# Two gated cross-attention layers, each followed by a mixture-of-experts feed-forward

A Trainium2 kernel in raw Bass, and a series of changes to it. Each change is traced through the code, then its result is given.

The kernel runs as a series of blocks in which each engine has its own instruction stream, and named semaphores order the streams inside a block. The first block loads the inputs, projects queries, keys and values with split-precision matmuls, quantises them, and splits the quantised queries and keys into three bf16 parts held in slots of `q_rows` and `k_rows`. The Tensor engine then transposes those slots head by head into PSUM banks 6 and 7, and the Scalar and Vector engines share the copies into `kstack` and `qstack` according to `STACK_ON_ACT`. Later blocks compute softmax attention, the output projection, expert routing and the expert feed-forward, with a second attention and expert layer after the first. Expert weights pass through a ring of four buffers, and each reuse of a buffer within a layer waits on a semaphore count.

## The inputs

The reference program's inputs, by name, type and shape:

~~~text
x: float32 [4, 256, 256]
ctx_2048: float32 [4, 256, 256]
g_xattn: float32 [2]
g_ffn: float32 [2]
L0_xattn_Wq: float32 [256, 256]
L0_xattn_bq: float32 [256]
L0_xattn_Wkv: float32 [256, 512]
L0_xattn_bkv: float32 [512]
L0_xattn_Wp: float32 [256, 256]
L0_xattn_bp: float32 [256]
L0_ffn_router_weight: float32 [32, 256]
L0_ffn_e_bias: float32 [32]
L0_ffn_Wg: float32 [32, 176, 256]
L0_ffn_Wu: float32 [32, 176, 256]
L0_ffn_Wd: float32 [32, 256, 176]
L0_ffn_sWg: float32 [352, 256]
L0_ffn_sWu: float32 [352, 256]
L0_ffn_sWd: float32 [256, 352]
L1_ffn_gate_w: float32 [256, 32]
L1_ffn_wg: float32 [32, 256, 96]
L1_ffn_wu: float32 [32, 256, 96]
L1_ffn_wd: float32 [32, 96, 256]
L1_ffn_sg: float32 [256, 192]
L1_ffn_su: float32 [256, 192]
L1_ffn_sd: float32 [192, 256]
~~~

## The kernel

This version passes the check below. Parts that the changes do not touch are left out, as marked.

~~~python
from contextlib import ExitStack
import concourse.bass as bass
from concourse import mybir
F32 = mybir.dt.float32
F32R = mybir.dt.float32r
F16 = mybir.dt.float16
BF16 = mybir.dt.bfloat16
ALU = mybir.AluOpType
ACT = mybir.ActivationFunctionType
AX = mybir.AxisListType
P = 128
T = 1024
NT = T // P
D = 256
KD = D // P
BANK = 512
NH = T // BANK
HEADS0, HD0 = 16, 16
Q_PARTS = (0, 0, 0, 1, 1, 1, 2, 2)
K_PARTS = (0, 1, 2, 0, 1, 2, 0, 1)
PAIRS = len(Q_PARTS)
assert PAIRS * HD0 == P
K_SLOTS = 5
ROUND = 1.5 * 2.0 ** 23
LIFT = 1024.0
QMAX, PMAX = 127.0, 255.0
SMIN = 1e-8
BATCH, SEQ = 4, 256
HEADS1, HD1 = 8, 32
EXPERTS = 32
ROWS = P // EXPERTS
GROUPS, GTOP = 8, 4
BIG = 3.0e38
EPS = 1e-5
RING = 4
class Chain:
    def __init__(self, engine, done):
        self.engine, self.done, self.count = engine, done, 0
# ... lines 39 to 42 left out
def build(nc, a, dbg=None):
    ctx = ExitStack()
    with ctx:
        def sb(name, shape, dt=F32, stack=ctx):
            return stack.enter_context(nc.sbuf_tensor(name, shape, dt))
        def sem(name):
            return ctx.enter_context(nc.semaphore(name))
        psum = ctx.enter_context(nc.psum_tensor("psum", [P, 8, BANK], F32))
        def bank(b, n=1):
            return psum[:, b:b + n, :].rearrange("p b n -> p (b n)")
        def bank16(b, dt):
            return bank(b).bitcast(dt)
        x = sb("x", [P, NT, D])
        xn = sb("xn", [P, NT, D])
# ... lines 57 to 59 left out
        actT_lo = sb("actT_lo", [P, KD, T], F32R)
        wp_raw = sb("wp_raw", [P, KD, D])
        wp_hi = sb("wp_hi", [P, KD, D], F32R)
        wp_lo = sb("wp_lo", [P, KD, D], F32R)
        rw_raw = sb("rw_raw", [P, 2, KD, EXPERTS])
        rw_hi = sb("rw_hi", [P, 2, KD, EXPERTS], F32R)
        rw_lo = sb("rw_lo", [P, 2, KD, EXPERTS], F32R)
        bp_b = sb("bp_b", [P, D])
        eb_b = sb("eb_b", [P, EXPERTS])
# ... lines 69 to 72 left out
        identb = sb("identb", [P, P], BF16)
        sv = sb("sv", [P, KD])
        out_scale = sb("out_scale", [P, KD])
        v16 = sb("v16", [P, NT, D], BF16)
        osb = sb("osb", [P, NT, D])
# ... lines 78 to 81 left out
        comb_p = sb("comb_p", [P, T])
        qstack = sb("qstack", [P, HEADS0, T], BF16)
        kstack = sb("kstack", [P, HEADS0, T], BF16)
        kflat = kstack[:, :, :].rearrange("p a n -> p (a n)")
        qflat = qstack[:, :, :].rearrange("p a n -> p (a n)")
        at = {"k": 0, "q": 0}
        def in_stack(which, n, dt):
            size = n * (2 if dt == F32 else 1)
            at[which] += size
            return (kflat if which == "k" else qflat)[:, at[which] - size:at[which]].bitcast(dt)
        wkv_raw = in_stack("k", KD * 2 * D, F32).rearrange("p (k n) -> p k n", k=KD)
        wq_raw = in_stack("k", KD * D, F32).rearrange("p (k n) -> p k n", k=KD)
        vT = in_stack("q", KD * T, F32).rearrange("p (k t) -> p k t", k=KD)
        viT = in_stack("q", KD * T, BF16).rearrange("p (k t) -> p k t", k=KD)
        k_rows = in_stack("q", NT * HEADS0 * K_SLOTS * HD0, BF16).rearrange("p (x r d) -> p x r d", r=K_SLOTS, d=HD0)
        assert max(at.values()) <= HEADS0 * T
        with ExitStack() as prep:
            wq_hi = sb("wq_hi", [P, KD, D], F32R, prep)
# ... lines 100 to 106 left out
            tok2 = sb("tok2", [P, NT, D], F32, prep)
            q_rows = sb("q_rows", [P, NT * HEADS0, PAIRS, HD0], BF16, prep)
            amax = sb("amax", [P, NT * HEADS0], F32, prep)
            step_of = sb("step_of", [P, NT * HEADS0], F32, prep)
            inv = sb("inv", [P, NT * HEADS0], F32, prep)
            vmax = sb("vmax", [P, KD], F32, prep)
            vinv = sb("vinv", [P, KD], F32, prep)
        e = sb("e", [P, 2, T])
        p16 = sb("p16", [P, 2, T], F16)
        pT = sb("pT", [P, 2, NT, P], BF16)
        nmax = sb("nmax", [P, 2])
        esum = sb("esum", [P, HEADS0, NT])
        rden = sb("rden", [P, 2, NT])
        wraw = sb("wraw", [P, RING, 3 * D])
# ... lines 121 to 127 left out
        def view(which, n):
            space, at = (kspace, taken["k"]) if which == "k" else (qspace, taken["q"])
            taken[which] = at + n
            return space[:, at:at + n]
        s_g = view("k", T)
        u_c = view("k", T)
# ... lines 134 to 157 left out
        def mm3(pe, out, l_hi, l_lo, r_hi, r_lo, start=True, stop=True, **kw):
            pe.matmul(out, l_hi, r_hi, start=start, stop=False, **kw)
            pe.matmul(out, l_hi, r_lo, start=False, stop=False, **kw)
            return pe.matmul(out, l_lo, r_hi, start=False, stop=stop, **kw)
        def norm_stats(dve, step, src, done):
            for t in range(NT):
                step(dve.bn_stats(stats[:, t, :], src[:, t, :])) if t == NT - 1 else \
                    dve.bn_stats(stats[:, t, :], src[:, t, :])
            for t in range(NT):
                last = dve.bn_aggr(mv[:, t, :], stats[:, t, :])
            last.then_inc(done, 1)
        def norm_rstd(pool, step, stats_ready, done):
            pool.wait_ge(stats_ready, 1)
            step(pool.tensor_scalar(rstd[:, :], mv[:, :, 1], 1.0, EPS, ALU.mult, ALU.add))
            pool.tensor_tensor(rstd[:, :], rstd[:, :], half[:, :], ALU.pow).then_inc(done, 1)
        def norm_apply(dve, rstd_ready, done):
            dve.wait_ge(rstd_ready, 1)
            for t in range(NT):
                dve.tensor_scalar(xn[:, t, :], x[:, t, :], mv[:, t, 0:1], rstd[:, t:t + 1],
                                  ALU.subtract, ALU.mult).then_inc(done, 1)
        c1 = {n: sem("c1_" + n) for n in (
            "dve", "pool", "act", "ident", "wkv_hi", "wkv_lo", "wq_hi", "wq_lo", "ctx_hi", "ctx_lo", "stats",
            "rstd", "xn", "k_ps", "k_sb", "v_ps", "v_sb", "x_ps", "x_hi", "x_lo", "q_ps", "q_sb",
            "k_hat", "k_high", "k_rest", "k_mid", "k_low", "k_rows", "q_hat", "q_high", "q_rest", "q_mid", "q_low",
            "q_rows", "st_ps", "st_a", "st_d", "vi", "vt_ps", "v16", "late")}
        FIRST_ACT, FIRST_DVE = 7, 13
        STACK_ON_ACT = [i < FIRST_ACT or i >= FIRST_DVE and i % 5 in (0, 2) for i in range(2 * HEADS0)]
        def stack_copied(i):
            mine = STACK_ON_ACT[i]
            return c1["st_a" if mine else "st_d"], sum(1 for v in STACK_ON_ACT[:i + 1] if v == mine)
        by_head = "p t (h d) -> p (t h) d"
        tokh = tok[:, :, :].rearrange(by_head, h=HEADS0)
        tokh2 = tok2[:, :, :].rearrange(by_head, h=HEADS0)
        def over_dims(v):
            return v.unsqueeze(2).to_broadcast([P, NT * HEADS0, HD0])
        def stack_out(copy, i):
            dst = (kstack, qstack)[i // HEADS0]
            return copy(dst[:, i % HEADS0, :], bank16(6 + i % 2, BF16))
        with nc.Block() as block:
            @block.sync
            def _(sp):
                for k in range(KD):
                    sp.dma_start(ctxT[:, k, :], a["ctxT"][k * P:(k + 1) * P, :]).then_inc(ld["ctxT"], 16)
                sp.dma_start(x[:, :, :], a["x"].rearrange("(n p) d -> p n d", p=P)).then_inc(ld["x"], 16)
                sp.dma_start(wq_raw, a["Wq"].rearrange("(k p) n -> p k n", p=P)).then_inc(ld["wq"], 16)
                sp.dma_start(ctok[:, :, :], a["ctx"].rearrange("(n p) d -> p n d", p=P)).then_inc(ld["ctok"], 16)
                sp.dma_start(wp_raw[:, :, :], a["Wp"].rearrange("(k p) n -> p k n", p=P)).then_inc(ld["wp"], 16)
                sp.dma_start(rw_raw[:, :, :, :], a["rw"].rearrange("l (k p) n -> p l k n", p=P)).then_inc(ld["rw"], 16)
            @block.gpsimd
            def _(pool):
                step = Chain(pool, c1["pool"])
                pool.memset(half[:, :], -0.5)
                step(pool.memset(ident[:, :], 0.0))
                step(pool.affine_select(out=ident[:, :], in_=ident[:, :], compare_op=ALU.not_equal, fill=1.0,
                                        base=0, pattern=[[-1, P]], channel_multiplier=1))
                pool.tensor_copy(ident16[:, :], ident[:, :]).then_inc(c1["ident"], 1)
                pool.tensor_copy(identb[:, :], ident[:, :]).then_inc(c1["ident"], 1)
                pool.wait_ge(c1["wkv_hi"], 1)
                pool.tensor_tensor(wkv_lo[:, :, :], wkv_raw, wkv_hi[:, :, :].bitcast(F32),
                                   ALU.subtract).then_inc(c1["wkv_lo"], 1)
                norm_rstd(pool, step, c1["stats"], c1["rstd"])
                pool.wait_ge(c1["wq_hi"], 1)
                pool.tensor_tensor(wq_lo[:, :, :], wq_raw, wq_hi[:, :, :].bitcast(F32),
                                   ALU.subtract).then_inc(c1["wq_lo"], 1)
                pool.wait_ge(c1["late"], 2)
                pool.tensor_tensor(wp_lo[:, :, :], wp_raw[:, :, :], wp_hi[:, :, :].bitcast(F32), ALU.subtract)
                pool.tensor_tensor(rw_lo[:, :, :, :], rw_raw[:, :, :, :], rw_hi[:, :, :, :].bitcast(F32), ALU.subtract)
            @block.scalar
            def _(act):
                act.dma_start(wkv_raw, a["Wkv"].rearrange("(k p) n -> p k n", p=P)).then_inc(ld["wkv"], 16)
                act.dma_start(bk_b[:, :], a["bk"].partition_broadcast(P)).then_inc(ld["b"], 16)
                act.dma_start(bv_c[:, :], a["bv"]).then_inc(ld["b"], 16)
                act.dma_start(bq_b[:, :], a["bq"].partition_broadcast(P)).then_inc(ld["b"], 16)
                act.dma_start(bp_b[:, :], a["bp"].partition_broadcast(P)).then_inc(ld["b"], 16)
                act.dma_start(eb_b[:, :], a["e_bias"].partition_broadcast(P)).then_inc(ld["b"], 16)
                act.dma_start(gates[:, 0:2], a["g_xattn"].partition_broadcast(P)).then_inc(ld["g"], 16)
                act.dma_start(gates[:, 2:4], a["g_ffn"].partition_broadcast(P)).then_inc(ld["g"], 16)
                act.wait_ge(ld["wkv"], 16)
                act.activation(wkv_hi[:, :, :], wkv_raw, ACT.Copy).then_inc(c1["wkv_hi"], 1)
                act.wait_ge(ld["ctxT"], 32)
                for k in range(KD):
                    act.activation(actT_hi[:, k, :], ctxT[:, k, :], ACT.Copy).then_inc(c1["ctx_hi"], 1)
                act.wait_ge(ld["wq"], 16)
                act.activation(wq_hi[:, :, :], wq_raw, ACT.Copy).then_inc(c1["wq_hi"], 1)
                act.wait_ge(ld["g"], 32)
                act.activation(tgate[:, :], gates[:, :], ACT.Tanh)
                act.wait_ge(ld["b"], 80)
                for c in range(KD):
                    for n in range(NH):
                        u = c * NH + n
                        act.wait_ge(c1["v_ps"], u + 1)
                        act.activation(vT[:, c, n * BANK:(n + 1) * BANK], bank(2 + u % 2), ACT.Identity,
                                       bias=bv_c[:, c:c + 1]).then_inc(c1["v_sb"], 1)
                for k in range(KD):
                    for n in range(NH):
                        u = k * NH + n
                        act.wait_ge(c1["x_ps"], u + 1)
                        act.activation(actT_hi[:, k, n * BANK:(n + 1) * BANK], bank(4 + u % 2),
                                       ACT.Copy).then_inc(c1["x_hi"], 1)
                act.wait_ge(c1["k_hat"], 1)
                act.activation(k_rows[:, :, 0, :], tokh, ACT.Copy).then_inc(c1["k_high"], 1)
                act.wait_ge(ld["wp"], 16)
                act.activation(wp_hi[:, :, :], wp_raw[:, :, :], ACT.Copy).then_inc(c1["late"], 1)
                act.wait_ge(ld["rw"], 16)
                act.activation(rw_hi[:, :, :, :], rw_raw[:, :, :, :], ACT.Copy).then_inc(c1["late"], 1)
                act.wait_ge(c1["k_rest"], 1)
                act.activation(k_rows[:, :, 1, :], tokh2, ACT.Copy).then_inc(c1["k_mid"], 1)
                def stacks(first, last):
                    for i in range(first, last):
                        if STACK_ON_ACT[i]:
                            act.wait_ge(c1["st_ps"], i + 1)
                            stack_out(lambda o, p_: act.activation(o, p_, ACT.Copy), i).then_inc(c1["st_a"], 1)
                stacks(0, FIRST_ACT)
                act.wait_ge(c1["q_hat"], 1)
                act.activation(q_rows[:, :, 0, :], tokh, ACT.Copy).then_inc(c1["q_high"], 1)
                act.wait_ge(c1["q_rest"], 1)
                act.activation(q_rows[:, :, 3, :], tokh2, ACT.Copy).then_inc(c1["q_mid"], 1)
                stacks(FIRST_ACT, 2 * HEADS0)
            @block.vector
            def _(dve):
                step = Chain(dve, c1["dve"])
                for k in range(KD):
                    dve.wait_ge(c1["ctx_hi"], k + 1)
                    dve.tensor_tensor(actT_lo[:, k, :], ctxT[:, k, :], actT_hi[:, k, :].bitcast(F32),
                                      ALU.subtract).then_inc(c1["ctx_lo"], 1)
                dve.wait_ge(ld["x"], 16)
                norm_stats(dve, step, x, c1["stats"])
                dve.wait_ge(ld["b"], 80)
                def evacuate(u, ps, sb_, bias_b):
                    dve.wait_ge(ps, u + 1)
                    dve.tensor_tensor(tok[:, 2 * u:2 * u + 2, :],
                                      bank(u % 2).rearrange("p (t n) -> p t n", t=2),
                                      bias_b[:, :].unsqueeze(1).to_broadcast([P, 2, D]),
                                      ALU.add).then_inc(sb_, 1)
                def quantize(scale, name):
                    step(dve.tensor_reduce(amax[:, :], tokh, AX.X, ALU.max, apply_absolute_value=True))
                    if scale != 1.0:
                        step(dve.tensor_scalar(amax[:, :], amax[:, :], scale, None, ALU.mult))
                    step(dve.tensor_scalar(step_of[:, :], amax[:, :], 1.0 / QMAX, SMIN, ALU.mult, ALU.max))
                    step(dve.reciprocal(inv[:, :], step_of[:, :]))
                    if scale != 1.0:
                        step(dve.tensor_scalar(inv[:, :], inv[:, :], scale, None, ALU.mult))
                    step(dve.tensor_tensor(tokh2, tokh, over_dims(inv[:, :]), ALU.mult))
                    step(dve.tensor_scalar(tokh2, tokh2, ROUND, ROUND, ALU.add, ALU.subtract))
                    dve.tensor_tensor(tokh, tokh2, over_dims(step_of[:, :]), ALU.mult).then_inc(c1[name + "_hat"], 1)
                def repeat(rows, slots, src):
                    for slot in slots:
                        last = dve.tensor_copy(rows[:, :, slot, :], rows[:, :, src, :])
                    return last
                def rest(rows, again, name):
                    dve.wait_ge(c1[name + "_high"], 1)
                    dve.tensor_tensor(tokh2, tokh, rows[:, :, 0, :], ALU.subtract).then_inc(c1[name + "_rest"], 1)
                    repeat(rows, again, 0)
                def lowest(rows, mid, again, low, name):
                    dve.wait_ge(c1[name + "_mid"], 1)
                    dve.tensor_tensor(rows[:, :, low, :], tokh2, rows[:, :, mid, :],
                                      ALU.subtract).then_inc(c1[name + "_low"], 1)
                    repeat(rows, again, mid).then_inc(c1[name + "_rows"], 1)
                for u in range(2):
                    evacuate(u, c1["k_ps"], c1["k_sb"], bk_b)
                norm_apply(dve, c1["rstd"], c1["xn"])
                for u in range(2, NT // 2):
                    evacuate(u, c1["k_ps"], c1["k_sb"], bk_b)
                dve.wait_ge(c1["k_sb"], NT // 2)
                for k in range(KD):
                    for n in range(NH):
                        u = k * NH + n
                        dve.wait_ge(c1["x_hi"], u + 1)
                        cut = slice(n * BANK, (n + 1) * BANK)
                        dve.tensor_tensor(actT_lo[:, k, cut], bank(4 + u % 2), actT_hi[:, k, cut].bitcast(F32),
                                          ALU.subtract).then_inc(c1["x_lo"], 1)
                quantize(1.0, "k")
                dve.wait_ge(c1["v_sb"], KD * NH)
                step(dve.tensor_reduce(vmax[:, :], vT, AX.X, ALU.max, apply_absolute_value=True))
                rest(k_rows, (3,), "k")
                step(dve.tensor_scalar(sv[:, :], vmax[:, :], 1.0 / QMAX, SMIN, ALU.mult, ALU.max))
                step(dve.reciprocal(vinv[:, :], sv[:, :]))
                for c in range(KD):
                    last = dve.tensor_scalar(vT[:, c, :], vT[:, c, :], vinv[:, c:c + 1], ROUND, ALU.mult, ALU.add)
                step(last)
                lowest(k_rows, 1, (4,), 2, "k")
                dve.tensor_scalar(viT, vT, ROUND, None, ALU.subtract).then_inc(c1["vi"], 1)
                dve.tensor_scalar(out_scale[:, :], sv[:, :], 1.0 / PMAX, None, ALU.mult)
                for u in range(NT // 2):
                    evacuate(u, c1["q_ps"], c1["q_sb"], bq_b)
                dve.wait_ge(c1["q_sb"], NT // 2)
                def stacks(first, last):
                    for i in range(first, last):
                        if not STACK_ON_ACT[i]:
                            dve.wait_ge(c1["st_ps"], i + 1)
                            stack_out(dve.tensor_copy, i).then_inc(c1["st_d"], 1)
                quantize(HD0 ** -0.5, "q")
                stacks(0, FIRST_ACT + 3)
                rest(q_rows, (1, 2), "q")
                stacks(FIRST_ACT + 3, FIRST_DVE)
                lowest(q_rows, 3, (4, 5), 6, "q")
                dve.wait_ge(c1["q_low"], 1)
                repeat(q_rows, (7,), 6).then_inc(c1["q_rows"], 1)
                for c in range(KD):
                    dve.wait_ge(c1["vt_ps"], c + 1)
                    dve.tensor_copy(v16[:, :, c * P:(c + 1) * P],
                                    bank16(2 + c, BF16).rearrange("p (t n) -> p t n", t=NT)).then_inc(c1["v16"], 1)
                stacks(FIRST_DVE, 2 * HEADS0)
            @block.tensor
            def _(pe):
                def project_tokens(w_hi, w_lo, ps, sb_):
                    for u in range(NT // 2):
                        if u >= 2:
                            pe.wait_ge(sb_, u - 1)
                        for j in range(2):
                            tt = slice((2 * u + j) * P, (2 * u + j + 1) * P)
                            for k in range(KD):
                                last = mm3(pe, bank(u % 2)[:, j * D:(j + 1) * D], actT_hi[:, k, tt],
                                           actT_lo[:, k, tt], w_hi[:, k, 0:D], w_lo[:, k, 0:D],
                                           start=k == 0, stop=k == KD - 1)
                        last.then_inc(ps, 1)
                pe.wait_ge(c1["wkv_lo"], 1)
                pe.wait_ge(c1["ctx_lo"], KD)
# ... lines 376 to 398 left out
                def stack(i):
                    if i >= 2:
                        pe.wait_ge(*stack_copied(i - 2))
                    is_q, h = divmod(i, HEADS0)
                    flat = (k_rows, q_rows[:, :, :, :])[is_q].rearrange("p (t h) r d -> p t h (r d)", h=HEADS0)
                    into = bank16(6 + i % 2, BF16)
                    for t in range(NT):
                        at_ = slice(t * P, (t + 1) * P)
                        if is_q:
                            last = pe.transpose(into[:, at_], flat[:, t, h, :], identb[:, :])
                        else:
                            for side in range(2):
                                last = pe.transpose(into[side * P // 2:(side + 1) * P // 2, at_],
                                                    flat[:, t, h, side * HD0:side * HD0 + P // 2], identb[:, :])
                    last.then_inc(c1["st_ps"], 1)
                pe.wait_ge(c1["x_lo"], KD * NH)
                pe.wait_ge(c1["wq_lo"], 1)
                pe.wait_ge(c1["k_sb"], NT // 2)
                project_tokens(wq_hi, wq_lo, c1["q_ps"], c1["q_sb"])
                pe.wait_ge(c1["k_rows"], 1)
                for i in range(2):
                    stack(i)
                pe.wait_ge(c1["vi"], 1)
                for c in range(KD):
                    for t in range(NT):
                        last = pe.transpose(bank16(2 + c, BF16)[:, t * P:(t + 1) * P],
                                            viT[:, c, t * P:(t + 1) * P], identb[:, :])
                    last.then_inc(c1["vt_ps"], 1)
                for i in range(2, HEADS0):
                    stack(i)
                pe.wait_ge(c1["v16"], KD)
                pe.wait_ge(c1["q_rows"], 2)
                for i in range(HEADS0, 2 * HEADS0):
                    stack(i)
        if dbg == 1:
            return
        TURN = 2 * NT
        ACT_TILES = 3
        TILES_OF = (range(ACT_TILES), range(ACT_TILES, NT))
        c2 = {n: sem("c2_" + n) for n in (
            "pool_go", "max", "rden", "scores", "exp", "p16", "pT_a", "pT_d", "pT_act", "pT_dve", "out_ps", "out_sb", "wraw")}
        def in_turns(engine, turns, body):
            body(0, True, False)
            with engine.Fori(1, turns - 1) as turn:
                body(turn, False, False)
            body(turns - 1, False, True)
        wt = {layer: [sem(f"w_ld{layer}_{i}") for i in range(RING)] for layer in range(2)}
        TILES = {0: a["wffn0"].shape[0], 1: a["wffn1"].shape[0]}
        with nc.Block() as block:
            @block.sync
            def _(sp):
                for j in range(RING):
                    sp.dma_start(wraw[:, j, :], a["wffn0"][j]).then_inc(wt[0][j], 16)
            @block.tensor
            def _(pe):
# ... lines 454 to 471 left out
                def body(turn, first, last_turn):
# ... lines 473 to 492 left out
                    if last_turn:
                        attend(turn, TURN - 1)
                in_turns(pe, HEADS0 // 2, body)
            @block.scalar
            def _(act):
                def copy_out(turn, u):
                    act.wait_ge(c2["pT_a"], turn * TURN + u + 1)
                    act.activation(pT[:, u % 2, 0:ACT_TILES, :],
                                   bank16(4, F16)[:, 0:ACT_TILES * P].rearrange("p (k q) -> p k q", q=P),
                                   ACT.Copy, bias=-LIFT).then_inc(c2["pT_act"], 1)
                def body(turn, first, last_turn):
                    for u in range(TURN):
                        s = turn * TURN + u
                        head, qt = turn * 2 + u // NT, u % NT
                        act.wait_ge(c2["max"], s + 1)
                        if not (first and u < 2):
                            act.wait_ge(c2["p16"], s - 1)
                        act.activation(e[:, u % 2, :], bank(2 * (u % 2), 2), ACT.Exp, bias=nmax[:, u % 2:u % 2 + 1],
                                       accum_out=esum[:, bass.ds(head, 1), qt]).then_inc(c2["exp"], 1)
                        if not (first and u == 0):
                            copy_out(turn, u - 1)
                    if last_turn:
                        copy_out(turn, TURN - 1)
                in_turns(act, HEADS0 // 2, body)
            @block.vector
            def _(dve):
                def copy_out(turn, u):
                    dve.wait_ge(c2["pT_d"], turn * TURN + u + 1)
                    dve.tensor_scalar(pT[:, u % 2, ACT_TILES:NT, :],
                                      bank16(5, F16)[:, 0:(NT - ACT_TILES) * P].rearrange("p (k q) -> p k q", q=P),
                                      LIFT, None, ALU.subtract).then_inc(c2["pT_dve"], 1)
                def head_sums(turn, n):
                    head = turn * 2 + n
# ... lines 526 to 528 left out
                def head_out(turn, n):
# ... lines 530 to 532 left out
                    dve.tensor_tensor(osb[:, :, bass.ds(head * HD0, HD0)],
                                      bank(6 + n % 2)[:, 0:NT * HD0].rearrange("p (t d) -> p t d", t=NT),
                                      rden[:, n % 2, :].unsqueeze(2).to_broadcast([P, NT, HD0]),
                                      ALU.mult).then_inc(c2["out_sb"], 1)
                def body(turn, first, last_turn):
                    for u in range(TURN):
# ... lines 539 to 549 left out
                    if last_turn:
# ... lines 551 to 553 left out
                        head_out(turn, 1)
                in_turns(dve, HEADS0 // 2, body)
            @block.gpsimd
            def _(pool):
                def body(turn, first, last_turn):
                    for u in range(TURN):
                        s = turn * TURN + u
                        pool.wait_ge(c2["exp"], s + 1)
                        if not (first and u < 2):
                            pool.wait_ge(c2["pT_d"], s - 1)
                        pool.sem_inc(c2["pool_go"], 1)
                        pool.tensor_scalar(p16[:, u % 2, :], e[:, u % 2, :], PMAX, LIFT, ALU.mult,
                                           ALU.add).then_inc(c2["p16"], 1)
                in_turns(pool, HEADS0 // 2, body)
        if dbg == 2:
            return
        def transposed(pe, src, ps, freed):
            for k in range(KD):
                for n in range(NH):
# ... lines 573 to 575 left out
                    for j in range(BANK // P):
                        last = pe.transpose(bank(4 + u % 2)[:, j * P:(j + 1) * P],
                                            src[:, n * (BANK // P) + j, k * P:(k + 1) * P], ident[:, :])
                    last.then_inc(ps, 1)
        def split_hi(act, ps, done, scale=None):
            for k in range(KD):
                for n in range(NH):
                    u = k * NH + n
                    act.wait_ge(ps, u + 1)
                    act.activation(actT_hi[:, k, n * BANK:(n + 1) * BANK], bank(4 + u % 2), ACT.Copy,
                                   scale=scale[:, k:k + 1] if scale is not None else 1.0).then_inc(done, 1)
        def split_lo(dve, hi_done, done, scale=None):
            for k in range(KD):
                for n in range(NH):
# ... lines 590 to 613 left out
        def combine(dve, step, scale, done):
# ... lines 615 to 619 left out
            dve.tensor_scalar(comb4, chosen.unsqueeze(3).to_broadcast([P, NT, EXPERTS, ROWS]), scale, None,
                              ALU.mult).then_inc(done, 1)
        def route0(dve, step, scores_ready, done):
            step(dve.memset(gpad[:, :, GROUPS:GROUPS + 4], BIG))
# ... lines 624 to 664 left out
                def _(pool):
                    norm_rstd(pool, Chain(pool, c["pool"]), c["stats"], c["rstd"])
                @block.scalar
                def _(act):
                    split_hi(act, c["x_ps"], c["x_hi"])
                    act.wait_ge(c["route_ps"], 1)
                    act.activation(score, bank(1)[:, 0:NT * EXPERTS].rearrange("p (t e) -> p t e", t=NT),
                                   ACT.Sigmoid).then_inc(c["score"], 1)
                    act.wait_ge(c["comb_ps"], 1)
                    act.activation(comb_p[:, :], bank(2, 2), ACT.Copy)
                @block.vector
                def _(dve):
                    step = Chain(dve, c["dve"])
                    norm_stats(dve, step, x, c["stats"])
                    norm_apply(dve, c["rstd"], c["xn"])
                    split_lo(dve, c["x_hi"], c["x_lo"])
                    (route0, route1)[layer](dve, step, c["score"], c["comb"])
                @block.tensor
                def _(pe):
                    pe.wait_ge(c["xn"], NT)
                    transposed(pe, xn, c["x_ps"], c["x_lo"])
                    pe.wait_ge(c["x_lo"], KD * NH)
                    router_product(pe, layer, 1, c["route_ps"])
                    combine_transposed(pe, c["comb"], c["comb_ps"])
        def experts(layer, name):
# ... lines 690 to 702 left out
            def peeled(j):
                return isinstance(j, int)
            with nc.Block() as block:
                @block.sync
                def _(sp):
                    def load(j, slot):
                        at = j if peeled(j) else sp.snap(j)
                        sp.wait_ge(c["w_lo"], j - RING + 1)
                        sp.dma_start(wraw[:, slot, :], weights[bass.ds(at, 1)].rearrange("a p n -> (a p) n")).then_inc(w_ld[slot], 16)
                    with sp.Fori(1, routed // RING) as turn:
                        for i in range(RING):
                            load(turn * RING + i, i)
                    for j in range(routed, tiles):
                        load(j, j % RING)
                @block.gpsimd
                def _(pool):
                    def body(j, i, turn, _):
                        pool.wait_ge(c["w_hi"], j + 1)
                        pool.tensor_tensor(wlo[:, i, :], wraw[:, i, :], whi[:, i, :].bitcast(F32),
                                           ALU.subtract).then_inc(c["w_lo"], 1)
                    in_loop(pool, body)
                @block.scalar
                def _(act):
                    def weights_hi(j, i, n):
                        act.wait_ge(w_ld[i], n * 16)
                        if not (peeled(j) and j < RING):
                            act.wait_ge(c["down"], j - RING + 1)
                        act.activation(whi[:, i, :], wraw[:, i, :], ACT.Copy).then_inc(c["w_hi"], 1)
                    def body(j, i, turn, _):
                        for n in range(NH):
                            cut = slice(n * BANK, (n + 1) * BANK)
                            act.wait_ge(c["g_ps"], j * NH + n + 1)
                            if not (peeled(j) and j == 0):
                                act.wait_ge(c["h"], (j - 1) * NH + n + 1)
                            act.activation(s_g[:, cut], bank(4 + n), ACT.Silu).then_inc(c["silu"], 1)
                        for n in range(NH):
                            cut = slice(n * BANK, (n + 1) * BANK)
                            act.wait_ge(c["h"], j * NH + n + 1)
                            act.activation(h_hi[:, i % 2, cut], h_f[:, cut], ACT.Copy).then_inc(c["h_hi"], 1)
                        if not (peeled(j) and j + RING - 1 >= tiles):
                            ahead = i + RING - 1
                            weights_hi(j + RING - 1, ahead % RING, turn + 1 + ahead // RING)
                    for j in range(RING - 1):
                        weights_hi(j, j, 1)
                    in_loop(act, body)
                @block.vector
                def _(dve):
                    def body(j, i, turn, is_routed):
                        for n in range(NH):
                            cut = slice(n * BANK, (n + 1) * BANK)
                            dve.wait_ge(c["u_ps"], j * NH + n + 1)
                            if not (peeled(j) and j == 0):
                                dve.wait_ge(c["h"], (j - 1) * NH + n + 1)
                            if is_routed:
                                dve.tensor_tensor(u_c[:, cut], bank(6 + n), comb_p[:, cut], ALU.mult).then_inc(c["uc"], 1)
                            else:
                                dve.tensor_copy(u_c[:, cut], bank(6 + n)).then_inc(c["uc"], 1)
                            dve.wait_ge(c["silu"], j * NH + n + 1)
                            dve.wait_ge(c["uc"], j * NH + n + 1)
                            if not (peeled(j) and j == 0):
                                dve.wait_ge(c["h_lo"], (j - 1) * NH + n + 1)
                            dve.tensor_tensor(h_f[:, cut], s_g[:, cut], u_c[:, cut], ALU.mult).then_inc(c["h"], 1)
                        for n in range(NH):
                            cut = slice(n * BANK, (n + 1) * BANK)
                            dve.wait_ge(c["h_hi"], j * NH + n + 1)
                            dve.tensor_tensor(h_lo[:, i % 2, cut], h_f[:, cut], h_hi[:, i % 2, cut].bitcast(F32),
                                              ALU.subtract).then_inc(c["h_lo"], 1)
                    in_loop(dve, body)
                @block.tensor
# ... lines 772 to 802 left out
        def expert_sum(name):
            c = {n: sem(f"{name}_{n}") for n in ("y_a", "y_d", "t_ps", "x")}
            def on_act(act):
                act.activation(yT[:, 0, :], bank(0, 2), ACT.Copy).then_inc(c["y_a"], 1)
            def on_dve(dve, gate):
                dve.tensor_copy(yT[:, 1, :], bank(2, 2)).then_inc(c["y_d"], 1)
                for q in range(NT // 2):
                    dve.wait_ge(c["t_ps"], q + 1)
                    dve.scalar_tensor_tensor(x[:, 2 * q:2 * q + 2, :], bank(4 + q).rearrange("p (t n) -> p t n", t=2),
                                             tgate[:, gate:gate + 1], x[:, 2 * q:2 * q + 2, :],
                                             ALU.mult, ALU.add).then_inc(c["x"], 1)
            def on_pe(pe):
                pe.wait_ge(c["y_a"], 1)
# ... lines 816 to 825 left out
        with nc.Block() as block:
            @block.scalar
            def _(act):
                split_hi(act, c3["o_ps"], c3["o_hi"], out_scale)
            @block.tensor
            def _(pe):
                transposed(pe, osb, c3["o_ps"], c3["o_lo"])
                pe.wait_ge(c3["o_lo"], KD * NH)
                for u in range(NT // 2):
                    for j in range(2):
                        tt = slice((2 * u + j) * P, (2 * u + j + 1) * P)
                        for k in range(KD):
                            last = mm3(pe, bank(u)[:, j * D:(j + 1) * D], actT_hi[:, k, tt], actT_lo[:, k, tt],
                                       wp_hi[:, k, :], wp_lo[:, k, :], start=k == 0, stop=k == KD - 1)
                    last.then_inc(c3["y_ps"], 1)
            @block.vector
            def _(dve):
                split_lo(dve, c3["o_hi"], c3["o_lo"], out_scale)
                for u in range(NT // 2):
                    two = slice(2 * u, 2 * u + 2)
                    dve.wait_ge(c3["y_ps"], u + 1)
                    dve.tensor_tensor(xn[:, two, :], bank(u).rearrange("p (t n) -> p t n", t=2),
                                      bp_b[:, :].unsqueeze(1).to_broadcast([P, 2, D]), ALU.add).then_inc(c3["y"], 1)
                    dve.wait_ge(c3["y"], u + 1)
                    dve.scalar_tensor_tensor(x[:, two, :], xn[:, two, :], tgate[:, 0:1], x[:, two, :], ALU.mult, ALU.add)
# ... lines 851 to 859 left out
        PER_TILE = P // HD1
# ... lines 861 to 864 left out
        with nc.Block() as block:
            @block.sync
            def _(sp):
                for j in range(RING):
                    sp.dma_start(wraw[:, j, :], a["wffn1"][j]).then_inc(wt[1][j], 16)
            @block.gpsimd
            def _(pool):
                norm_rstd(pool, Chain(pool, c6["pool"]), c6["stats"], c6["rstd"])
                pool.wait_ge(c6["xn"], NT)
                def body(turn, first, last_turn):
                    for slot in range(2):
                        t = turn * 2 + slot
                        if not first:
                            pool.wait_ge(c6["out_ps"], (t - 1) * PER_TILE)
                        pool.tensor_copy(a1q[:, slot, :], xn[:, bass.ds(t, 1), :].rearrange("p a n -> p (a n)"))
                        pool.tensor_copy(a1k[:, slot, :], ctok[:, bass.ds(t, 1), :].rearrange("p a n -> p (a n)"))
                        pool.tensor_copy(a1v[:, slot, :, :], ctxT[:, :, bass.ds(t * P, P)]).then_inc(c6["staged"], 1)
                in_turns(pool, NT // 2, body)
            @block.scalar
            def _(act):
                sum_act(act)
                def copy_out(turn, u):
                    act.wait_ge(c6["pT_ps"], turn * TURN1 + u + 1)
                    act.activation(a1pT[:, u % 2, :, :], bank(2 + u % 2).rearrange("p (k m) -> p k m", k=2),
                                   ACT.Copy).then_inc(c6["pT"], 1)
                def body(turn, first, last_turn):
                    for u in range(TURN1):
                        s = turn * TURN1 + u
                        act.wait_ge(c6["bias"], s + 1)
                        if not (first and u < 2):
                            act.wait_ge(c6["pT_ps"], s - 1)
                        for m in range(2):
                            last = act.activation(a1p[:, u % 2, m, :], bank(u % 2)[:, m * D:(m + 1) * D], ACT.Exp,
                                                  bias=a1nb[:, u % 2, m:m + 1], scale=SCALE1,
                                                  accum_out=a1sum[:, u % 2, m:m + 1])
                        last.then_inc(c6["exp"], 1)
                        if not (first and u == 0):
                            copy_out(turn, u - 1)
                    if last_turn:
                        copy_out(turn, TURN1 - 1)
                in_turns(act, NT // 2, body)
            @block.vector
            def _(dve):
# ... lines 908 to 921 left out
                def tile_out(turn, n):
# ... lines 923 to 925 left out
                    dve.scalar_tensor_tensor(xt, bank(4 + n % 2)[:, 0:D], tgate[:, 1:2], xt, ALU.mult,
                                             ALU.add).then_inc(c6["x"], 1)
                def body(turn, first, last_turn):
                    for u in range(TURN1):
# ... lines 930 to 933 left out
                        dve.wait_ge(c6["max"], s + 1)
                        dve.tensor_scalar(a1nb[:, u % 2, :], a1mx[:, u % 2, :], -SCALE1, None, ALU.mult).then_inc(c6["bias"], 1)
                        if not (first and u == 0):
                            normalize(turn, u - 1)
# ... lines 938 to 996 left out
            def _(act):
                sum1_act(act)
            @block.vector
            def _(dve):
                sum1_dve(dve, 3)
            @block.tensor
            def _(pe):
                sum1_pe(pe)
            @block.sync
            def _(sp):
                o = a["out"].rearrange("(n p) d -> p n d", p=P)
                for q in range(NT // 2):
                    sp.wait_ge(c8["x"], q + 1)
                    sp.dma_start(o[:, 2 * q:2 * q + 2, :], x[:, 2 * q:2 * q + 2, :]).then_inc(stored, 16)
                sp.wait_ge(stored, 16 * (NT // 2))
L0_TILES, L1_TILES = 176 // ROWS, 96 // ROWS
def _columns(w, tile_rows=P):
    import numpy as np
    n = w.shape[1] // P
    return np.ascontiguousarray(w.reshape(KD, P, n, P).transpose(2, 1, 0, 3))
# ... lines 1017 to 1020 left out
    def cols(w):
        return w.reshape(e_, d, j, ROWS).transpose(1, 2, 0, 3).reshape(d, j * P)
# ... lines 1023 to 1049 left out
def kernel(**inputs):
# ... lines 1051 to 1055 left out
    dram = {k[3:]: nc.dram_tensor(k, v.shape, mybir.dt.from_np(v.dtype), kind="ExternalInput").ap()
            for k, v in arrays.items()}
    dram["out"] = nc.dram_tensor("out", (T, D), F32, kind="ExternalOutput").ap()
# ... lines 1059 to 1062 left out
~~~

## The check

Each version is built for the chip and then run in the instruction-level simulator with its race detector on. The run must end, and the outputs must be finite and agree with the reference within bounds. A version can fail by a data race (a PSUM bank conflict among them), a semaphore race, a deadlock, NaN or inf, wrong values, a read of memory that it has not written, or a refusal by the build. The simulator fills memory that was never written with NaN and refuses most reads of bytes that still belong to an earlier tile.

## Change 1, to the kernel above

~~~diff
--- before.py
+++ after.py
@@ -219,9 +219,17 @@
                 pool.wait_ge(c1["wq_hi"], 1)
                 pool.tensor_tensor(wq_lo[:, :, :], wq_raw, wq_hi[:, :, :].bitcast(F32),
                                    ALU.subtract).then_inc(c1["wq_lo"], 1)
-                pool.wait_ge(c1["late"], 2)
-                pool.tensor_tensor(wp_lo[:, :, :], wp_raw[:, :, :], wp_hi[:, :, :].bitcast(F32), ALU.subtract)
-                pool.tensor_tensor(rw_lo[:, :, :, :], rw_raw[:, :, :, :], rw_hi[:, :, :, :].bitcast(F32), ALU.subtract)
+                for rows, waits, src, dst in ((k_rows, "k_high", 0, (3,)), (k_rows, "k_mid", 1, (4,)),
+                                              (q_rows, "q_high", 0, (1, 2)), (q_rows, "q_mid", 3, (4, 5))):
+                    if waits == "q_high":
+                        pool.wait_ge(c1["late"], 2)
+                        pool.tensor_tensor(wp_lo[:, :, :], wp_raw[:, :, :], wp_hi[:, :, :].bitcast(F32), ALU.subtract)
+                        pool.tensor_tensor(rw_lo[:, :, :, :], rw_raw[:, :, :, :], rw_hi[:, :, :, :].bitcast(F32),
+                                           ALU.subtract)
+                    pool.wait_ge(c1[waits], 1)
+                    for d in dst:
+                        last = pool.tensor_scalar(rows[:, :, d, :], rows[:, :, src, :], 1.0, None, ALU.mult)
+                    last.then_inc(c1["k_rows" if rows is k_rows else "q_rows"], 1)
             @block.scalar
             def _(act):
                 act.dma_start(wkv_raw, a["Wkv"].rearrange("(k p) n -> p k n", p=P)).then_inc(ld["wkv"], 16)
@@ -300,19 +308,13 @@
                     step(dve.tensor_tensor(tokh2, tokh, over_dims(inv[:, :]), ALU.mult))
                     step(dve.tensor_scalar(tokh2, tokh2, ROUND, ROUND, ALU.add, ALU.subtract))
                     dve.tensor_tensor(tokh, tokh2, over_dims(step_of[:, :]), ALU.mult).then_inc(c1[name + "_hat"], 1)
-                def repeat(rows, slots, src):
-                    for slot in slots:
-                        last = dve.tensor_copy(rows[:, :, slot, :], rows[:, :, src, :])
-                    return last
-                def rest(rows, again, name):
+                def rest(rows, name):
                     dve.wait_ge(c1[name + "_high"], 1)
                     dve.tensor_tensor(tokh2, tokh, rows[:, :, 0, :], ALU.subtract).then_inc(c1[name + "_rest"], 1)
-                    repeat(rows, again, 0)
-                def lowest(rows, mid, again, low, name):
+                def lowest(rows, mid, low, name):
                     dve.wait_ge(c1[name + "_mid"], 1)
                     dve.tensor_tensor(rows[:, :, low, :], tokh2, rows[:, :, mid, :],
                                       ALU.subtract).then_inc(c1[name + "_low"], 1)
-                    repeat(rows, again, mid).then_inc(c1[name + "_rows"], 1)
                 for u in range(2):
                     evacuate(u, c1["k_ps"], c1["k_sb"], bk_b)
                 norm_apply(dve, c1["rstd"], c1["xn"])
@@ -329,13 +331,13 @@
                 quantize(1.0, "k")
                 dve.wait_ge(c1["v_sb"], KD * NH)
                 step(dve.tensor_reduce(vmax[:, :], vT, AX.X, ALU.max, apply_absolute_value=True))
-                rest(k_rows, (3,), "k")
+                rest(k_rows, "k")
                 step(dve.tensor_scalar(sv[:, :], vmax[:, :], 1.0 / QMAX, SMIN, ALU.mult, ALU.max))
                 step(dve.reciprocal(vinv[:, :], sv[:, :]))
                 for c in range(KD):
                     last = dve.tensor_scalar(vT[:, c, :], vT[:, c, :], vinv[:, c:c + 1], ROUND, ALU.mult, ALU.add)
                 step(last)
-                lowest(k_rows, 1, (4,), 2, "k")
+                lowest(k_rows, 1, 2, "k")
                 dve.tensor_scalar(viT, vT, ROUND, None, ALU.subtract).then_inc(c1["vi"], 1)
                 dve.tensor_scalar(out_scale[:, :], sv[:, :], 1.0 / PMAX, None, ALU.mult)
                 for u in range(NT // 2):
@@ -348,11 +350,11 @@
                             stack_out(dve.tensor_copy, i).then_inc(c1["st_d"], 1)
                 quantize(HD0 ** -0.5, "q")
                 stacks(0, FIRST_ACT + 3)
-                rest(q_rows, (1, 2), "q")
+                rest(q_rows, "q")
                 stacks(FIRST_ACT + 3, FIRST_DVE)
-                lowest(q_rows, 3, (4, 5), 6, "q")
+                lowest(q_rows, 3, 6, "q")
                 dve.wait_ge(c1["q_low"], 1)
-                repeat(q_rows, (7,), 6).then_inc(c1["q_rows"], 1)
+                dve.tensor_copy(q_rows[:, :, 7, :], q_rows[:, :, 6, :]).then_inc(c1["q_rows"], 1)
                 for c in range(KD):
                     dve.wait_ge(c1["vt_ps"], c + 1)
                     dve.tensor_copy(v16[:, :, c * P:(c + 1) * P],
@@ -415,7 +417,8 @@
                 pe.wait_ge(c1["wq_lo"], 1)
                 pe.wait_ge(c1["k_sb"], NT // 2)
                 project_tokens(wq_hi, wq_lo, c1["q_ps"], c1["q_sb"])
-                pe.wait_ge(c1["k_rows"], 1)
+                pe.wait_ge(c1["k_low"], 1)
+                pe.wait_ge(c1["k_rows"], 2)
                 for i in range(2):
                     stack(i)
                 pe.wait_ge(c1["vi"], 1)
@@ -427,7 +430,7 @@
                 for i in range(2, HEADS0):
                     stack(i)
                 pe.wait_ge(c1["v16"], KD)
-                pe.wait_ge(c1["q_rows"], 2)
+                pe.wait_ge(c1["q_rows"], 3)
                 for i in range(HEADS0, 2 * HEADS0):
                     stack(i)
         if dbg == 1:
~~~

The change moves the repeated-slot copies of `k_rows` and `q_rows`, all but slot 7 of `q_rows`, from the Vector engine to GpSimd, and adjusts the waits before `stack`. Two things are to be checked: whether the waits on `k_low`, `k_rows` and `q_rows` together cover every slot that `stack` reads, and whether each GpSimd copy starts only after its source slot is written.

For keys, `stack` transposes columns 0 to 63 and 16 to 79 of a head, which at 16 columns a slot is slots 0 to 4. Slot 2 raises `k_low`. GpSimd raises `k_rows` once for slot 3, behind its wait on `k_high`, and once for slot 4, behind `k_mid`, so a count of 2 covers slots 0, 1, 3 and 4. For queries, `q_rows` gets three increments: after slots 1 and 2, after 4 and 5, and after slot 7, whose copy stands behind `dve.wait_ge(c1["q_low"], 1)`. The wait for 3 needs all of them and so covers all eight slots. One increment serves a pair of copies because, in the Trainium skill's "GPSIMD Engine Reference", a core starts an instruction after its share of the one before.

The sources are slots 0 and 1 of `k_rows` and 0 and 3 of `q_rows`. The Scalar engine raises `k_high`, `k_mid`, `q_high` and `q_mid` on exactly those writes, and `pool.wait_ge(c1[waits], 1)` precedes each copy. Both `k_rows` increments come before GpSimd waits on `q_high`, so no circle forms.

Verdict: it passes the check.

Result: the version passed the check.

## Change 2, on top of change 1

~~~diff
--- before.py
+++ after.py
@@ -430,7 +430,7 @@
                 for i in range(2, HEADS0):
                     stack(i)
                 pe.wait_ge(c1["v16"], KD)
-                pe.wait_ge(c1["q_rows"], 3)
+                pe.wait_ge(c1["q_rows"], 2)
                 for i in range(HEADS0, 2 * HEADS0):
                     stack(i)
         if dbg == 1:
~~~

The change lowers the Tensor engine's wait on `q_rows` before the second half of the `stack` calls from 3 to 2. Two things are to be checked: whether `q_rows` at 2, together with `v16` at `KD`, implies that GpSimd has written slots 1, 2, 4 and 5, and whether the same waits imply that the Vector engine has written slots 6 and 7.

Three instructions raise `q_rows`. GpSimd raises it after slots 1 and 2, and again after slots 4 and 5, in the order of its loop; the Vector engine raises it on the copy into slot 7. That copy stands in front of the two `v16` copies, on a queue that the Trainium skill's "PSUM — Partial Sum Buffer" calls strict FIFO. With `v16` at `KD`, the Vector engine's increment is therefore already in the count, and a count of 2 needs only GpSimd's first one. Nothing in either wait stands for slots 4 and 5.

Slots 6 and 7 are covered, since the slot 7 copy follows the wait on `q_low`.

`q_mid` releases both the Vector engine's slot 6 and GpSimd's two copies of 128 × 16 elements per partition, and no line then orders those copies before `stack(HEADS0)`. That call transposes all eight slots. Slots 4 and 5 have no other writer, so while GpSimd is still copying they hold the fill of unwritten memory, and the transposes carry NaN into the PSUM bank.

Verdict: it produces NaN or inf.

Result: the version produced NaN or inf.

~~~text
NonfiniteError: psum has 32768 nan elements, 25%
~~~

## Change 3, to the kernel above

~~~diff
--- before.py
+++ after.py
@@ -415,7 +415,9 @@
                 pe.wait_ge(c1["wq_lo"], 1)
                 pe.wait_ge(c1["k_sb"], NT // 2)
                 project_tokens(wq_hi, wq_lo, c1["q_ps"], c1["q_sb"])
-                pe.wait_ge(c1["k_rows"], 1)
+                pe.wait_ge(c1["k_high"], 1)
+                pe.wait_ge(c1["k_mid"], 1)
+                pe.wait_ge(c1["k_low"], 1)
                 for i in range(2):
                     stack(i)
                 pe.wait_ge(c1["vi"], 1)
@@ -427,7 +429,9 @@
                 for i in range(2, HEADS0):
                     stack(i)
                 pe.wait_ge(c1["v16"], KD)
-                pe.wait_ge(c1["q_rows"], 2)
+                pe.wait_ge(c1["q_high"], 1)
+                pe.wait_ge(c1["q_mid"], 1)
+                pe.wait_ge(c1["q_low"], 1)
                 for i in range(HEADS0, 2 * HEADS0):
                     stack(i)
         if dbg == 1:
~~~

The change replaces the Tensor engine's waits on `k_rows` and `q_rows` with waits on the high, mid and low semaphores of each. Two things are to be checked: whether slots 3 and 4 of `k_rows` are written before `stack(0)` reads them, and whether every slot filled by `repeat` in `q_rows` is written before `stack(HEADS0)` reads it.

The Vector engine writes slot 3 in `rest(k_rows, (3,), "k")` and slot 4 in `lowest`, after the subtraction that raises `k_low`. Behind them in its program stand `viT`, `out_scale` and the four query evacuations, each of which raises `q_sb`. Before `stack(0)` the Tensor engine runs `project_tokens(wq_hi, wq_lo, c1["q_ps"], c1["q_sb"])`, whose `pe.wait_ge(sb_, u - 1)` asks for `q_sb` at 1 and then 2. The Trainium skill's "PSUM — Partial Sum Buffer" calls the Vector engine's queue strict FIFO, and here the second evacuation stands behind the copies into slots 3 and 4 on that queue. Two evacuations complete means slots 3 and 4 are in place; the new waits cover slots 0, 1 and 2.

In `q_rows`, `repeat` fills slots 1 and 2, then 4 and 5, then 7. All these copies precede the two `v16` copies on the Vector engine, and `pe.wait_ge(c1["v16"], KD)` still stands before `stack(HEADS0)`. The first `v16` copy lies between slot 7 and the increment that completes the count. Slots 0, 3 and 6 are covered by `q_high`, `q_mid` and `q_low`.

Verdict: it passes the check.

Result: the version passed the check.

## Change 4, on top of change 1

~~~diff
--- before.py
+++ after.py
@@ -185,6 +185,7 @@
         def stack_copied(i):
             mine = STACK_ON_ACT[i]
             return c1["st_a" if mine else "st_d"], sum(1 for v in STACK_ON_ACT[:i + 1] if v == mine)
+        Q_AFTER = 8
         by_head = "p t (h d) -> p (t h) d"
         tokh = tok[:, :, :].rearrange(by_head, h=HEADS0)
         tokh2 = tok2[:, :, :].rearrange(by_head, h=HEADS0)
@@ -275,12 +276,12 @@
                         if STACK_ON_ACT[i]:
                             act.wait_ge(c1["st_ps"], i + 1)
                             stack_out(lambda o, p_: act.activation(o, p_, ACT.Copy), i).then_inc(c1["st_a"], 1)
-                stacks(0, FIRST_ACT)
+                stacks(0, Q_AFTER)
                 act.wait_ge(c1["q_hat"], 1)
                 act.activation(q_rows[:, :, 0, :], tokh, ACT.Copy).then_inc(c1["q_high"], 1)
                 act.wait_ge(c1["q_rest"], 1)
                 act.activation(q_rows[:, :, 3, :], tokh2, ACT.Copy).then_inc(c1["q_mid"], 1)
-                stacks(FIRST_ACT, 2 * HEADS0)
+                stacks(Q_AFTER, 2 * HEADS0)
             @block.vector
             def _(dve):
                 step = Chain(dve, c1["dve"])
@@ -308,10 +309,9 @@
                     step(dve.tensor_tensor(tokh2, tokh, over_dims(inv[:, :]), ALU.mult))
                     step(dve.tensor_scalar(tokh2, tokh2, ROUND, ROUND, ALU.add, ALU.subtract))
                     dve.tensor_tensor(tokh, tokh2, over_dims(step_of[:, :]), ALU.mult).then_inc(c1[name + "_hat"], 1)
-                def rest(rows, name):
+                def lower_parts(rows, mid, low, name):
                     dve.wait_ge(c1[name + "_high"], 1)
                     dve.tensor_tensor(tokh2, tokh, rows[:, :, 0, :], ALU.subtract).then_inc(c1[name + "_rest"], 1)
-                def lowest(rows, mid, low, name):
                     dve.wait_ge(c1[name + "_mid"], 1)
                     dve.tensor_tensor(rows[:, :, low, :], tokh2, rows[:, :, mid, :],
                                       ALU.subtract).then_inc(c1[name + "_low"], 1)
@@ -329,17 +329,15 @@
                         dve.tensor_tensor(actT_lo[:, k, cut], bank(4 + u % 2), actT_hi[:, k, cut].bitcast(F32),
                                           ALU.subtract).then_inc(c1["x_lo"], 1)
                 quantize(1.0, "k")
+                lower_parts(k_rows, 1, 2, "k")
                 dve.wait_ge(c1["v_sb"], KD * NH)
                 step(dve.tensor_reduce(vmax[:, :], vT, AX.X, ALU.max, apply_absolute_value=True))
-                rest(k_rows, "k")
                 step(dve.tensor_scalar(sv[:, :], vmax[:, :], 1.0 / QMAX, SMIN, ALU.mult, ALU.max))
                 step(dve.reciprocal(vinv[:, :], sv[:, :]))
                 for c in range(KD):
-                    last = dve.tensor_scalar(vT[:, c, :], vT[:, c, :], vinv[:, c:c + 1], ROUND, ALU.mult, ALU.add)
-                step(last)
-                lowest(k_rows, 1, 2, "k")
+                    step(dve.tensor_scalar(vT[:, c, :], vT[:, c, :], vinv[:, c:c + 1], ROUND, ALU.mult, ALU.add))
+                dve.tensor_scalar(out_scale[:, :], sv[:, :], 1.0 / PMAX, None, ALU.mult)
                 dve.tensor_scalar(viT, vT, ROUND, None, ALU.subtract).then_inc(c1["vi"], 1)
-                dve.tensor_scalar(out_scale[:, :], sv[:, :], 1.0 / PMAX, None, ALU.mult)
                 for u in range(NT // 2):
                     evacuate(u, c1["q_ps"], c1["q_sb"], bq_b)
                 dve.wait_ge(c1["q_sb"], NT // 2)
@@ -349,17 +347,14 @@
                             dve.wait_ge(c1["st_ps"], i + 1)
                             stack_out(dve.tensor_copy, i).then_inc(c1["st_d"], 1)
                 quantize(HD0 ** -0.5, "q")
-                stacks(0, FIRST_ACT + 3)
-                rest(q_rows, "q")
-                stacks(FIRST_ACT + 3, FIRST_DVE)
-                lowest(q_rows, 3, 6, "q")
+                lower_parts(q_rows, 3, 6, "q")
                 dve.wait_ge(c1["q_low"], 1)
                 dve.tensor_copy(q_rows[:, :, 7, :], q_rows[:, :, 6, :]).then_inc(c1["q_rows"], 1)
                 for c in range(KD):
                     dve.wait_ge(c1["vt_ps"], c + 1)
                     dve.tensor_copy(v16[:, :, c * P:(c + 1) * P],
                                     bank16(2 + c, BF16).rearrange("p (t n) -> p t n", t=NT)).then_inc(c1["v16"], 1)
-                stacks(FIRST_DVE, 2 * HEADS0)
+                stacks(0, 2 * HEADS0)
             @block.tensor
             def _(pe):
                 def project_tokens(w_hi, w_lo, ps, sb_):
~~~

The change merges `rest` and `lowest` into `lower_parts`, moves all Vector-engine stack copies after `v16`, and splits the Scalar engine's `stacks` at `Q_AFTER`. Two things are to be checked: whether `q_high`, `q_mid` and `vt_ps` can all be signalled before the Vector engine copies any stack, and whether `vT`, `sv` and `tokh2` are complete before each reordered instruction reads them.

In `STACK_ON_ACT` indices 0 to 6 are true and 7 to 12 false. `stack(i)` waits for copy `i - 2`, so the Tensor engine gets through `stack(8)` on Scalar copies alone. It raises `vt_ps` between `stack(1)` and `stack(2)`, behind `vi`, which precedes the query evacuations. `stacks(0, Q_AFTER)` copies 0 to 6; then `q_high` needs `q_hat` and `q_mid` needs `q_rest`, both raised ahead of any Vector copy. `lower_parts`, slot 7 and `v16` therefore finish, and `stacks(0, 2 * HEADS0)` starts at index 7 and ascends, as `stack_copied` counts.

`vT` is read after `v_sb` reaches `KD * NH`, which is 4. Both scaling passes go through `step` before `viT` reads them, and `sv` goes through `step` before `reciprocal` and `out_scale` read it. In `lower_parts`, `tokh2` is overwritten after the `_high` wait, which follows the `_hat` multiply that read it. The Scalar engine reads it after `_rest`, and the low subtraction waits for `_mid`, so the value is complete at each read.

Verdict: it passes the check.

Result: the version passed the check.
